# A change to a kernel

A Trainium2 kernel in raw Bass. Each change is traced through the code before it is run; then its result is given, and at the end why.

## The inputs

From the reference program:

~~~python
kernel_name = 'mk_perceiver_d2_seqx_r2_3d34b5'
~~~

The reference program's inputs, by name, type and shape:

~~~text
x: float32 [8, 64, 512]
ctx_1024: float32 [8, 1601, 512]
L0_xattn_q_w: float32 [512, 512]
L0_xattn_q_b: float32 [512]
L0_xattn_k_w: float32 [512, 512]
L0_xattn_k_b: float32 [512]
L0_xattn_v_w: float32 [512, 512]
L0_xattn_v_b: float32 [512]
L0_xattn_o_w: float32 [512, 512]
L0_xattn_o_b: float32 [512]
L0_attn_Wq: float32 [512, 1024]
L0_attn_Wk: float32 [512, 1024]
L0_attn_Wv: float32 [512, 1024]
L0_attn_Wo: float32 [1024, 512]
L0_attn_bo: float32 [512]
L0_ffn_w_gate: float32 [1408, 512]
L0_ffn_w_up: float32 [1408, 512]
L0_ffn_w_down: float32 [512, 1408]
L1_xattn_Wq: float32 [512, 512]
L1_xattn_bq: float32 [512]
L1_xattn_Wk: float32 [512, 512]
L1_xattn_bk: float32 [512]
L1_xattn_Wv: float32 [512, 512]
L1_xattn_bv: float32 [512]
L1_xattn_Wo: float32 [512, 512]
L1_xattn_bo: float32 [512]
L1_xattn_rel_k_table: float32 [65, 32]
L1_xattn_rel_v_table: float32 [65, 32]
L1_attn_ln1_g: float32 [512]
L1_attn_ln1_b: float32 [512]
L1_attn_ln2_g: float32 [512]
L1_attn_ln2_b: float32 [512]
L1_attn_time_decay: float32 [512]
L1_attn_time_first: float32 [512]
L1_attn_time_mix_k: float32 [512]
L1_attn_time_mix_v: float32 [512]
L1_attn_time_mix_r: float32 [512]
L1_attn_att_Wk: float32 [512, 512]
L1_attn_att_Wv: float32 [512, 512]
L1_attn_att_Wr: float32 [512, 512]
L1_attn_att_Wo: float32 [512, 512]
L1_attn_cm_k: float32 [512]
L1_attn_cm_r: float32 [512]
L1_attn_ffn_Wk: float32 [2048, 512]
L1_attn_ffn_Wr: float32 [512, 512]
L1_attn_ffn_Wv: float32 [512, 2048]
L1_ffn_Win: float32 [512, 64]
L1_ffn_bin_: float32 [64]
L1_ffn_W1: float32 [64, 16]
L1_ffn_b1: float32 [64, 16]
L1_ffn_W2: float32 [64, 16]
L1_ffn_b2: float32 [64]
L1_ffn_Wout: float32 [64, 512]
L1_ffn_bout: float32 [512]
~~~

## The kernel

This version passes the check below. Parts that the changes do not touch are left out, as marked.

~~~python
from contextlib import ExitStack
import numpy as np
import concourse.bass as bass
from concourse import mybir
from concourse.alu_op_type import AluOpType as ALU
ACT = mybir.ActivationFunctionType
AX = mybir.AxisListType
F32 = mybir.dt.float32
F32R = mybir.dt.float32r
U32 = mybir.dt.uint32
P = 128
B, SQ, D = 8, 64, 512
SK = 1601
TOK = B * SQ
NT = TOK // P
KC = D // P
# ... lines 17 to 26 left out
    def __init__(self, eng, sem, base=0):
        self.eng, self.sem, self.n, self.base = eng, sem, 0, base
# ... lines 29 to 36 left out
class Region:
    def __init__(self, nc, at):
        self.nc, self.at, self.placed = nc, -(-at // 32) * 32, {}
    def tensor(self, name, shape, dt=F32):
        t = self.nc.alloc_sbuf_tensor_at(name, shape, dt, offset=self.at)
        self.placed[name] = (self.at, shape)
        self.at += -(-4 * int(np.prod(shape[1:])) // 32) * 32
        return t
    def rounded(self, name):
        at, shape = self.placed[name]
        return self.nc.alloc_sbuf_tensor_at(name + "_r", shape, F32R, offset=at)
# ... lines 48 to 52 left out
class Norm:
    def __init__(self, nc, sem, s, name):
# ... lines 55 to 59 left out
        self.xt_ready = sem(name + "_xt_ready")
# ... lines 61 to 63 left out
    def apply(self, dve, t, src, dst):
        dve.wait_ge(self.rstd_ready, 2 * t + 2)
        self.nc.vector.tensor_scalar(dst[:, t, :], src[:, t, :], self.mv[:, t, 0:1], self.rstd[:, t:t + 1],
                                     ALU.subtract, ALU.mult).then_inc(self.tile_ready, 1)
    def vector(self, dve, ch, src, dst):
        for t in range(NT):
            self.moments(ch, t, src)
        for t in range(NT):
            self.apply(dve, t, src, dst)
# ... lines 73 to 78 left out
    def tensor(self, pe, t, bank, src, ident):
        pe.wait_ge(self.tile_ready, t + 1)
        for c in range(KC):
            last = self.nc.tensor.transpose(bank[:, c * P:(c + 1) * P], src[:, t, c * P:(c + 1) * P], ident)
        last.then_inc(self.transposed, 1)
    def scalar(self, act, t, bank, xt):
        act.wait_ge(self.transposed, t + 1)
        self.nc.scalar.copy(xt[:, :, t * P:(t + 1) * P], bank.rearrange("p (c n) -> p c n", c=KC)).then_inc(self.xt_ready, 1)
def linear_to_tokens(nc, bank, xt, t, w, n0, n1, chunks=KC):
    for c in range(chunks):
        last = nc.tensor.matmul(bank[:, 0:n1 - n0], xt[:, c, t * P:(t + 1) * P], w[:, c, n0:n1],
                                start=(c == 0), stop=(c == chunks - 1))
    return last
def linear_to_features(nc, bank, w, g, xt, chunks=KC):
    for c in range(chunks):
        last = nc.tensor.matmul(bank, w[:, c, g * P:(g + 1) * P], xt[:, c, :], start=(c == 0), stop=(c == chunks - 1))
    return last
class Queries:
    def __init__(self, nc, s, turned, ready):
        self.nc, self.s, self.turned, self.ready = nc, s, turned, ready
    def scalar(self, act, t):
        act.wait_ge(self.turned, t + 1)
        for h in range(4):
            rows = slice(32 * h, 32 * h + 32)
            for b in range(2):
                self.nc.scalar.copy(self.s.BQ[rows, h // 2:HP:2, 2 * t + b, (h % 2) * SQ:(h % 2 + 1) * SQ],
                                    self.s.bank(4 + t)[rows, :].rearrange("p (g b q) -> p g b q", g=KC, b=2)[:, :, b, :]).then_inc(self.ready, 1)
    def tensor(self, pe, t):
        pe.wait_ge(self.ready, 8 * (t + 1))
# ... lines 108 to 119 stand in the diff
        k_roped, q_roped, kt_ps, qt_ps = sem("k_roped"), sem("q_roped"), sem("kt_ps"), sem("qt_ps")
        kq_in = sem("kq_in")
        dv, pl, bq_zero = sem("b1_dve_step"), sem("b1_pool_step"), sem("bq0_zero")
        bank = s.bank
        def rotate(eng, ch, y, out, tmp, t):
            yv = y[:, t, :].rearrange("p (h s j) -> p h s j", s=2, j=BLOCK)
            ov = out[:, t, :].rearrange("p (h j) -> p h j", j=BLOCK)
            tv = tmp[:, :].rearrange("p (h s j) -> p h s j", s=2, j=BLOCK)
            ch.add(eng.tensor_tensor(ov, y[:, t, :].rearrange("p (h j) -> p h j", j=BLOCK),
                                     over(rope[:, 0, :], 1, 2 * NH), ALU.mult))
            ch.add(eng.tensor_tensor(tv[:, :, 0, :], yv[:, :, 1, :], over(rope[:, 1, :], 1, NH), ALU.mult))
            ch.link(eng.tensor_tensor(tv[:, :, 1, :], yv[:, :, 0, :], over(rope[:, 2, :], 1, NH), ALU.mult))
            return eng.tensor_tensor(out[:, t, :], out[:, t, :], tmp[:, :], ALU.add)
        queries = Queries(nc, s, qt_ps, sem("bq0_in"))
        block = ctx.enter_context(nc.Block())
        @block.sync
        def _(sp):
            sp.dma_start(kvx[:], s.dram["ctx64"]).then_inc(l_ctx, 16)
            sp.dma_start(w0k[:], s.dram["w0k"]).then_inc(l_wk, 16)
            sp.dma_start(s.X[:], s.dram["x"]).then_inc(l_x, 16)
            sp.dma_start(s.bias["kb"][:], s.dram["kb"].partition_broadcast(P)).then_inc(l_kb, 16)
            sp.dma_start(w0v[:], s.dram["w0v"]).then_inc(l_wv, 16)
            sp.dma_start(s.ident[:], s.dram["ident"]).then_inc(l_const, 16)
            sp.dma_start(rope[:], s.dram["rope"]).then_inc(l_const, 16)
            sp.dma_start(s.mask[:], s.dram["mask"]).then_inc(l_const, 16)
            for n in ("vb", "qb", "ob", "bo"):
                sp.dma_start(s.bias[n][:], s.dram[n].partition_broadcast(P)).then_inc(l_const, 16)
            sp.dma_start(w0q[:], s.dram["w0q"]).then_inc(l_wq, 16)
# ... lines 148 to 171 stand in the diff
            for t in range(NT):
                pe.wait_ge(q_roped, t + 1)
                for g in range(KC):
                    last = nc.tensor.transpose(bank(4 + t)[:, g * P:(g + 1) * P], rq[:, t, g * P:(g + 1) * P], s.ident[:])
# ... lines 176 to 183 stand in the diff
                               bank(t).rearrange("p (g n) -> p g n", g=KC)).then_inc(kq_in, 1)
            act.wait_ge(bq_zero, 1)
            queries.scalar(act, 0)
        @block.gpsimd
        def _(pool):
            ch = Chain(pool, pl)
            ch.link(nc.gpsimd.memset(s.half[:], -0.5))
            nc.gpsimd.memset(s.BQ[:], 0.0).then_inc(bq_zero, 1)
            for t in range(NT):
                nm.pool(pool, t)
            pool.wait_ge(l_const, 16 * 7)
            for t in range(NT):
                pool.wait_ge(kv_out, t + 1)
                rotate(nc.gpsimd, ch, yk, rk, tk, t).then_inc(k_roped, 1)
                pool.wait_ge(k_roped, t + 1)
# ... lines 199 to 214 stand in the diff
                dve.wait_ge(q_out, t + 1)
                rotate(nc.vector, ch, yq, rq, tq, t).then_inc(q_roped, 1)
                dve.wait_ge(q_roped, t + 1)
    return queries
def small_attention(nc, sem, s, name, dh, scale, mask, w_out, out_bias, prefetch, at, nm, pt_at=None, beside=None, queries=None):
    with ExitStack() as ctx:
        m = Region(nc, at)
        sb = lambda n, shape: m.tensor(name + n, shape)
        per = P // dh
        groups = NH // per
        pairs_in_group = per // 2
        sc = s.XN[:].rearrange("p a n -> p (a n)").rearrange("p (t b h k) -> p t b h k", t=2, b=2, h=HP)
        pr = s.XT[:].rearrange("p a n -> p (a n)").rearrange("p (t h b k) -> p t h b k", t=2, h=HP, b=2)
        pT = (Region(nc, pt_at) if pt_at else m).tensor(name + "pT", [P, 2, HP, P])
        oT = sb("oT", [P, groups, TOK])
        mx, sm = sb("mx", [P, 2, 2, HP]), sb("sm", [P, 2, 2, HP])
        assert m.at <= nc.sbuf_usable_end
        s_ps, s_free, shifted, exped, p_ready = (sem(name + n) for n in ("s_ps", "s_free", "shifted", "exped", "p_ready"))
        pt_ps, pt_out, o_ps, o_out, y_ps, x_done = (sem(name + n) for n in ("pt_ps", "pt_out", "o_ps", "o_out", "y_ps", "x_done"))
        xb_ready, dv = sem(name + "xb_ready"), sem(name + "dve_step")
        bank = s.bank
        block = ctx.enter_context(nc.Block())
        @block.sync
        def _(sp):
            for n, dst, src in prefetch:
                sp.dma_start(dst, src).then_inc(s.loaded[n], 16)
        @block.tensor
        def _(pe):
# ... lines 243 to 273 left out
            def project(t):
                pe.wait_ge(o_out, t + 1)
                if t >= 2:
                    pe.wait_ge(x_done, t - 1)
                linear_to_tokens(nc, bank(6 + t % 2), oT, t, s.w[w_out], 0, D, groups).then_inc(y_ps, 1)
            pe.wait_ge(s.loaded[w_out], 16)
            scores(0)
            for t in range(NT):
                if t + 1 < NT:
                    scores(t + 1)
                if t >= 1:
                    project(t - 1)
                values(t)
                context(t)
            project(NT - 1)
        @block.vector
        def _(dve):
            ch = Chain(dve, dv)
            def residual(t):
# ... lines 293 to 296 left out
                nm.moments(ch, t, s.X)
            def soften(t):
# ... lines 299 to 308 left out
                last = nc.vector.tensor_tensor(sc[:, t % 2], both, mx[:, t % 2].unsqueeze(3).broadcast_to([P, 2, HP, SQ]),
                                               ALU.subtract)
# ... lines 311 to 334 left out
            for t in range(NT - 1):
                nm.apply(dve, t, s.X, s.XN)
            residual(NT - 1)
            nm.apply(dve, NT - 1, s.X, s.XN)
        @block.scalar
        def _(act):
# ... lines 341 to 347 left out
            for t in range(NT):
# ... lines 349 to 353 left out
                nc.scalar.copy(pT[:, t % 2].rearrange("p h n -> p (h n)"),
                               s.PS[:, 2:4, :].rearrange("p b n -> p (b n)")).then_inc(pt_out, 1)
                act.wait_ge(o_ps, t + 1)
                nc.scalar.copy(oT[:, :, t * P:(t + 1) * P].rearrange("p g (b q) -> p b g q", b=2),
# ... lines 358 to 361 left out
        def _(pool):
            for t in range(NT):
                nc.gpsimd.tensor_tensor(s.X[:, t, :], s.X[:, t, :], s.bias[out_bias][:], ALU.add).then_inc(xb_ready, 1)
            for t in range(NT):
                nm.pool(pool, t)
def split_product(nc, bank, parts, chunks=KC):
    (w_hi, w_lo), (x_hi, x_lo) = parts
    k = 0
    for w, x in ((w_hi, x_hi), (w_lo, x_hi), (w_hi, x_lo)):
        for c in range(chunks):
            last = nc.tensor.matmul(bank, w(c), x(c), start=(k == 0), stop=(k == 3 * chunks - 1))
            k += 1
    return last
# ... lines 375 to 377 left out
class GateRounding:
    GRIDS = 4
    def __init__(self, nc, sem, s):
        self.nc, self.s, self.wg = nc, s, s.w["wg"]
        self.grids = Region(nc, s.xn_at).tensor("gate_grid", [P, self.GRIDS, D])
        self.loaded = [sem(f"gate_loaded{g}") for g in range(len(GATE_GROUPS))]
        self.divided, self.sized, self.added, self.rounded = (
            sem("gate_" + n) for n in ("divided", "sized", "added", "rounded"))
    def scale_of(self, r):
        return self.s.gate_scale[:, r].unsqueeze(2).broadcast_to([P, D // BLOCK, BLOCK])
    def load(self, sp):
        for g, (a, b) in enumerate(GATE_GROUPS):
            sp.dma_start(self.wg[:, a:b], self.s.dram["wg"][:, a:b]).then_inc(self.loaded[g], 16)
    def scales_of(self, dve, ch, g):
        v, (a, b) = self.nc.vector, GATE_GROUPS[g]
        dve.wait_ge(self.loaded[g], 16)
# ... lines 394 to 405 left out
    def size(self, act, r):
        act.wait_ge(self.divided, r + 1)
        if r >= self.GRIDS:
            act.wait_ge(self.rounded, r - self.GRIDS + 1)
# ... lines 410 to 412 left out
            q, grid = self.wg[:, r], self.grids[:, r % self.GRIDS]
            dve.wait_ge(self.sized, r + 1)
            self.nc.vector.scalar_tensor_tensor(q, grid, WeightRounding.GRID, q, ALU.max, ALU.add).then_inc(self.added, 1)
    def subtract(self, dve, *rows):
        for r in rows:
            q, grid = self.wg[:, r], self.grids[:, r % self.GRIDS]
            dve.wait_ge(self.added, r + 1)
            self.nc.vector.scalar_tensor_tensor(q, grid, WeightRounding.GRID, q, ALU.max, ALU.subtract).then_inc(self.rounded, 1)
    def join(self, dve, *rows):
        for r in rows:
            dve.wait_ge(self.rounded, r + 1)
            self.nc.vector.tensor_tensor(blocks(self.wg[:, r]), blocks(self.wg[:, r]), self.scale_of(r), ALU.mult)
def self_projections(nc, sem, s, nm):
    with ExitStack() as ctx:
        bq_zero = sem("bq1_zero")
        names = "k_ps k_out q_ps q_out v_ps v_out xt_hi xt_lo k_hi k_lo q_hi q_lo v_hi v_lo dve_step"
        S = {n: sem("b3_" + n) for n in names.split()}
        bank = s.bank
        m = Region(nc, s.tail)
# ... lines 432 to 438 stand in the diff
        group = lambda g: slice(g * P, (g + 1) * P)
        gate = GateRounding(nc, sem, s)
        block = ctx.enter_context(nc.Block())
        @block.sync
        def _(sp):
            gate.load(sp)
            sp.wait_ge(S["k_ps"], HP)
            sp.dma_start(s.w["w1o"][:], s.dram["w1o"]).then_inc(s.loaded["w1o"], 16)
            sp.wait_ge(S["q_ps"], HP)
            sp.dma_start(s.w["wu"][:, 0:WU_AHEAD], s.dram["wu"][:, 0:WU_AHEAD]).then_inc(s.loaded["wu"], 16)
        def to_features(pe, n, g, dst):
            pe.wait_ge(S[n + "_lo"], g + 1)
            return split_product(nc, dst, ((lambda c: hi[n][:, c, group(g)], lambda c: lo[n][:, c, group(g)]),
                                           (lambda c: xt_hi[:, c, :], lambda c: xt_lo[:, c, :])))
        @block.gpsimd
        def _(pool):
            nc.gpsimd.memset(s.BQ[:], 0.0).then_inc(bq_zero, 1)
        @block.tensor
        def _(pe):
            for t in range(NT):
                nm.tensor(pe, t, bank(t), s.XN, s.ident[:])
            pe.wait_ge(S["xt_lo"], NT)
            for g in range(HP):
                if g >= 2:
                    pe.wait_ge(S["k_out"], g - 1)
                to_features(pe, "k", g, bank(4 + g % 2)).then_inc(S["k_ps"], 1)
            for g in range(HP):
                if g >= 2:
                    pe.wait_ge(S["q_out"], 2 * (g - 1))
                to_features(pe, "q", g, bank(6 + g % 2)).then_inc(S["q_ps"], 1)
            for n in range(2 * NT):
                t, half = n // 2, slice(n % 2 * D, (n % 2 + 1) * D)
                pe.wait_ge(S["v_lo"], HP // 2 if n == 0 else HP)
                if n >= 4:
                    pe.wait_ge(S["v_out"], n - 3)
                split_product(nc, bank(n % 4), ((lambda c: xt_hi[:, c, group(t)], lambda c: xt_lo[:, c, group(t)]),
                                                (lambda c: hi["v"][:, c, half], lambda c: lo["v"][:, c, half]))).then_inc(S["v_ps"], 1)
        @block.scalar
        def _(act):
            def rounded(n, g):
                nc.scalar.copy(hi[n][:, :, group(g)], whole[n][:, :, group(g)]).then_inc(S[n + "_hi"], 1)
            act.wait_ge(s.loaded["w1k"], 16)
# ... lines 481 to 487 stand in the diff
            act.wait_ge(s.loaded["w1q"], 16)
            for g in range(HP):
                rounded("q", g)
            for r in range(GATE_ROWS):
                gate.size(act, r)
            act.wait_ge(bq_zero, 1)
            act.wait_ge(s.loaded["w1v"], 16)
            act.wait_ge(S["k_ps"], HP)
            for g in range(HP):
                rounded("v", g)
                act.wait_ge(S["q_ps"], g + 1)
                for h in range(2):
                    rows = slice(64 * h, 64 * h + 64)
                    nc.scalar.copy(s.BQ[rows, g, :, h * SQ:(h + 1) * SQ],
                                   bank(6 + g % 2)[rows, :].rearrange("p (b q) -> p b q", q=SQ)).then_inc(S["q_out"], 1)
                if 3 <= g <= 6:
                    gate.size(act, 1 + g)
            for r in range(8, IC):
                gate.size(act, r)
        @block.vector
        def _(dve):
            ch = Chain(dve, S["dve_step"])
            v = nc.vector
            def rest(n, g):
                dve.wait_ge(S[n + "_hi"], g + 1)
                v.tensor_tensor(lo[n][:, :, group(g)], whole[n][:, :, group(g)], hi[n][:, :, group(g)].bitcast(F32),
                                ALU.subtract).then_inc(S[n + "_lo"], 1)
            def key_out(g):
                dve.wait_ge(S["k_ps"], g + 1)
                v.tensor_copy(s.KT[:, g, :], bank(4 + g % 2)).then_inc(S["k_out"], 1)
            def value_out(n):
                dve.wait_ge(S["v_ps"], n + 1)
                v.tensor_copy(s.V[:, n // 2, n % 2 * D:(n % 2 + 1) * D], bank(n % 4)).then_inc(S["v_out"], 1)
# ... lines 521 to 527 stand in the diff
            key_out(1), rest("k", 5), gate.add(dve, 0, 1)
            key_out(2), rest("k", 6), gate.subtract(dve, 0, 1)
            key_out(3), rest("k", 7), gate.join(dve, 0, 1)
            key_out(4), gate.add(dve, 2, 3), gate.subtract(dve, 2)
            key_out(5), gate.subtract(dve, 3), gate.join(dve, 2, 3)
            key_out(6), rest("q", 0), rest("q", 1), rest("q", 2)
            key_out(7), rest("q", 3), rest("q", 4)
            rest("v", 0), gate.scales_of(dve, ch, 1)
            rest("v", 1), rest("q", 5), rest("q", 6)
            rest("v", 2), rest("q", 7), gate.divide(dve, 4, 5)
            rest("v", 3), gate.divide(dve, 6, 7)
            rest("v", 4), gate.add(dve, 4)
            rest("v", 5), gate.add(dve, 5), gate.subtract(dve, 4, 5)
            rest("v", 6), gate.join(dve, 4, 5), gate.add(dve, 6)
            rest("v", 7), gate.add(dve, 7), gate.subtract(dve, 6)
            value_out(0), gate.subtract(dve, 7), gate.join(dve, 6, 7)
            value_out(1), gate.scales_of(dve, ch, 2)
            value_out(2), gate.divide(dve, 8, 9, 10)
            value_out(3), gate.add(dve, 8, 9, 10)
            value_out(4), gate.subtract(dve, 8, 9, 10)
            value_out(5), gate.join(dve, 8, 9, 10)
            value_out(6), value_out(7)
class Fp4:
# ... lines 551 to 578 left out
    def complete(self, dve, ch, n, x):
# ... lines 580 to 583 left out
        ch.link(v.scalar_tensor_tensor(q, grid, self.GRID, q, ALU.max, ALU.subtract))
# ... lines 585 to 587 left out
class WeightRounding:
# ... lines 589 to 605 left out
    def vector(self, dve, ch, count):
        v = self.nc.vector
        for n in range(self.started, min(self.started + count, self.CHUNKS), 2):
            if n == 0:
                dve.wait_ge(self.s.loaded["wu"], 16)
            if n == 2:
                assert 2 * self.WIDTH <= WU_AHEAD * D
                dve.wait_ge(self.s.loaded["wu_rest"], 16)
# ... lines 614 to 626 left out
    def complete(self, dve, ch, n):
# ... lines 628 to 633 left out
        for k in pair:
            ch.add(v.scalar_tensor_tensor(q(k), grid(k), self.GRID, q(k), ALU.max, ALU.subtract))
# ... lines 636 to 641 left out
    def scalar(self, act, count):
        for n in range(self.measured, min(self.measured + count, self.CHUNKS)):
            act.wait_ge(self.divided, n + 1)
            self.nc.scalar.activation(self.grid[n % self.STAGES][:], self.q[n % self.STAGES][:], ACT.Abs,
                                      scale=self.GRID).then_inc(self.sized, 1)
            self.measured = n + 1
# ... lines 648 to 650 left out
def fp4_layer(nc, sem, s, nm, after):
    m = Region(nc, s.after_base)
# ... lines 653 to 656 left out
    assert m.at <= s.zone
    s.b6_at = m.at - wd_size
    b6 = Region(nc, s.b6_at)
    s.wq, s.raw_wk, s.raw_wv = (b6.tensor(n, [P, KC, D]) for n in ("wq", "raw_wk", "raw_wv"))
    assert b6.at <= s.zone
    s.b6_free = b6.at
    s.l_wq, s.l_wkv = sem("l_wq1"), sem("l_wkv1")
    wg, wu = s.w["wg"], s.w["wu"]
    raw = Region(nc, s.zone)
    wgT = raw.tensor("wgT", [P, KC, INNER])
    hT = raw.tensor("hT", [P, IC, TOK])
# ... lines 668 to 671 left out
    bank = s.bank
    HS = 3
    hs = [raw.tensor(f"silu_gate{r}", [P, D]) for r in range(HS)]
    assert raw.at <= nc.sbuf_usable_end
# ... lines 676 to 689 left out
    for name, j, _ in chunks:
        if name == "x":
            groups.append(([s.XN[:, j, c * P:(c + 1) * P] for c in range(KC)], s.XT[:, :, j * P:(j + 1) * P]))
# ... lines 693 to 706 left out
    with nc.Block() as block:
        @block.sync
        def _(sp):
            sp.dma_start(wd[:], s.dram["wd"]).then_inc(load_wd, 16)
            sp.wait_ge(turned_out, copied_by_scalar(ends[H0 - 1]))
            sp.dma_start(s.wq[:], s.dram["w3q"]).then_inc(s.l_wq, 16)
# ... lines 713 to 719 left out
        def _(dve):
            ch = Chain(dve, dv)
            def divide(n):
                name, j, x = chunks[n]
                if name == "x":
                    dve.wait_ge(nm.tile_ready, j + 1)
# ... lines 726 to 732 left out
            def whole(n):
# ... lines 734 to 748 left out
            whole(X0)
# ... lines 750 to 753 left out
            whole(X0 + 1), whole(X0 + 2), product(0), whole(X0 + 3), product(1), divide(D0), product(2), divide(D0 + 1)
# ... lines 755 to 763 left out
        def _(act):
            def empty(ks):
                for k in ks:
                    to = groups[k][1]
                    act.wait_ge(turned, k + 1)
                    nc.scalar.copy(to, bank(k % 2)[:, 0:to.shape[1] * P].rearrange("p (c n) -> p c n", n=P)).then_inc(turned_out, 1)
# ... lines 770 to 782 left out
        def _(pe):
# ... lines 784 to 796 left out
            for kind, k in ORDER:
# ... lines 798 to 800 left out
                elif kind == "gu":
# ... lines 802 to 807 left out
                    linear_to_tokens(nc, bank(2 + k % 2), s.XT, t, wgT, a, b).then_inc(g_ps, 1)
                    linear_to_tokens(nc, bank(4 + k % 2), s.XT, t, wuT, a, b).then_inc(u_ps, 1)
                elif kind == "down":
# ... lines 811 to 813 left out
                    linear_to_tokens(nc, bank(6 + k % 2), hT, k, wdT, 0, D, IC).then_inc(y_ps, 1)
# ... lines 815 to 819 left out
CH = 384
KT_TILES = -(-SK // P)
FIRST = SK - (KT_TILES - 1) * P
FIRST_CH = FIRST + CH
FIRST_EVEN = FIRST_CH + FIRST_CH % 2
NCH = 1 + (SK - FIRST_CH) // CH
# ... lines 826 to 867 left out
    at = [[] for _ in range(slots + 20)]
# ... lines 869 to 900 left out
def cross_attention(nc, sem, s, nm, after, after2):
    rel_scr = nc.dram_tensor("rel_scr", [B, PAIRS, P, SKEW], F32, kind="Internal").ap()
    p_scr = nc.dram_tensor("p_scr", [PAIRS, P, SKEW], F32, kind="Internal").ap()
    bank = s.bank
    m = Region(nc, s.after_base)
# ... lines 906 to 908 left out
    ctx_lo = [m.rounded(f"ctx_raw{r}") for r in range(2)]
# ... lines 910 to 916 left out
    qT = m.tensor("qT", [P, KC, TOK])
    s.YT = m.tensor("YT", [P, KC, TOK])
# ... lines 919 to 927 left out
    assert m.at <= nc.sbuf_usable_end, m.at - nc.sbuf_usable_end
    wq, raw_k, raw_v = s.wq, s.raw_wk, s.raw_wv
    l_wq, l_w = s.l_wq, s.l_wkv
    t6 = Region(nc, s.b6_free)
# ... lines 932 to 934 left out
    assert s.late_end <= e_at <= s.b6_at and t6.at <= e_at + 4 * PAIRS * SK
    wk = Region(nc, s.xn_at)
    wk_hi, wk_lo = wk.tensor("wk_hi", [P, KC, D], F32R), wk.tensor("wk_lo", [P, KC, D], F32R)
    names = ("l_small zeroed p_zeroed one_set q_ps q_out v_hi v_lo k_hi k_lo dve_step bias_ready relk_ready "
             "split_hi split_lo k_ps v_ps k_out_act k_out_dve v_out rel_ps rel_out_act rel_out_dve "
             "s_ps corrected s_out peaked exped t_ps et_out pv_done r_ps r_out inverted normed e_stored near_loaded "
             "biased y_ps added").split()
    S = {n: sem("x_" + n) for n in names}
# ... lines 943 to 946 left out
    BANK_T, BANK_O = 6, 7
# ... lines 948 to 996 left out
    with nc.Block() as block:
        @block.sync
        def _(sp):
# ... lines 1000 to 1018 left out
            for p, ba, items in PERIODS:
                if p == B:
                    sp.wait_ge(S["s_ps"], len(S_JOBS) * B)
                    sp.dma_start(s.w3o[:], s.dram["w3o"]).then_inc(s.loaded["w3o"], 16)
                    sp.dma_start(s.b3o[:], s.dram["b3o"].partition_broadcast(P)).then_inc(s.loaded["b3o"], 16)
# ... lines 1024 to 1033 left out
            for n in ("vecs", "awk", "awv", "awr", "awo", "fwr"):
                sp.dma_start(s.late[n][:], s.dram[n]).then_inc(s.loaded[n], 16)
        @block.gpsimd
        def _(pool):
# ... lines 1038 to 1040 left out
            for q in range(len(VISITS)):
# ... lines 1042 to 1048 left out
                nc.gpsimd.tensor_tensor(ctx_lo[r][:, :, 0:n], ctx_raw[r][:, :, 0:n], ctx_hi[r][:, :, 0:n].bitcast(F32),
                                        ALU.subtract).then_inc(S["split_lo"], 1)
            pool.wait_ge(s.loaded["b3o"], 16)
# ... lines 1052 to 1057 left out
        def _(pe):
            for t in range(NT):
                nm.tensor(pe, t, bank(t), s.XN, s.ident[:])
            pe.wait_ge(nm.xt_ready, NT)
            pe.wait_ge(l_wq, 16)
            for g in range(KC):
                linear_to_features(nc, bank(4 + g), wq, g, s.XT).then_inc(S["q_ps"], 1)
            def half_unit(unit, second):
                kind, q, b, c, j = unit
                n, r = NUMBER[unit], q % 2
                dst = bank(4 + n % 2)
                if not second:
# ... lines 1070 to 1074 left out
                    if q == 0:
                        pe.wait_ge(S["v_lo"], 1)
                        if kind == "k":
                            pe.wait_ge(S["k_lo"], KC)
                if kind == "k":
                    cols = (FIRST_EVEN, CH)[c > 0]
                    products = [(dst[:, 0:cols], w[:, kc, j * P:(j + 1) * P], x[:, kc, 0:cols])
                                for w, x in ((wk_hi, ctx_hi[r]), (wk_hi, ctx_lo[r]), (wk_lo, ctx_hi[r])) for kc in range(KC)]
                else:
                    k0, rows = keys_of_tile(j)
                    k0 -= keys_of_chunk(c)[0]
                    products = [(dst[0:rows, :], x[:, kc, k0:k0 + rows], w[:, kc, :])
# ... lines 1087 to 1092 left out
            def relative(b):
# ... lines 1094 to 1099 left out
                for o in range(OCT):
                    for gg in range(2):
                        for r in range(4):
                            rows = slice(32 * r, 32 * r + 32)
# ... lines 1104 to 1106 left out
            def scores(b, job):
# ... lines 1108 to 1117 left out
                for gg in range(2):
                    for r in range(4):
                        rows = slice(32 * r, 32 * r + 32)
# ... lines 1121 to 1123 left out
            def turn(b, j):
                last_batch = b == B - 1
                dst = bank((BANK_T, 0, 1)[j % 3] if last_batch else BANK_T)
# ... lines 1127 to 1141 left out
                for r in range(4):
                    last = nc.tensor.transpose(dst[0:n, r * P:(r + 1) * P], src(4 * o + r), s.ident[:])
# ... lines 1144 to 1173 left out
            def output(t):
                pe.wait_ge(s.loaded["w3o"], 16)
# ... lines 1176 to 1179 left out
                linear_to_tokens(nc, bank(2 + t % 2), s.YT, t, s.w3o, 0, D).then_inc(S["y_ps"], 1)
# ... lines 1181 to 1197 left out
        def _(act):
            for t in range(NT):
                nm.scalar(act, t, bank(t), s.XT)
            act.wait_ge(S["l_small"], 16 * 7)
            for g in range(KC):
                act.wait_ge(S["q_ps"], g + 1)
                nc.scalar.activation(qT[:, g, :], bank(4 + g), ACT.Identity, bias=bq[:, g:g + 1]).then_inc(S["q_out"], 1)
            act.wait_ge(l_w, 32)
            act.wait_ge(nm.transposed, NT)
            for g in range(KC):
                nc.scalar.copy(wk_hi[:, g], raw_k[:, g]).then_inc(S["k_hi"], 1)
# ... lines 1209 to 1216 left out
            def relative_copy(b):
# ... lines 1218 to 1220 left out
                for r in range(2):
                    nc.scalar.copy(rel_out[b % 2][:, :, r, :],
                                   bank(r)[:, 0:OCT * SKEW].rearrange("p (o k) -> p o k", o=OCT)).then_inc(S["rel_out_act"], 1)
            def turned(b, j):
# ... lines 1225 to 1230 left out
                nc.scalar.copy(ET[0:n, j % ET_RING, :], src[0:n, :]).then_inc(S["et_out"], 1)
# ... lines 1232 to 1238 left out
            def inverse_copy(b, step):
                act.wait_ge(S["r_ps"], 2 * b + step + 1)
                if step == 0:
                    nc.scalar.copy(inverse_rows[:], bank(BANK_T)[0:PAIRS, 0:P]).then_inc(S["r_out"], 1)
                else:
                    if b >= 1:
                        act.wait_ge(S["normed"], b)
                    nc.scalar.copy(spread[:], bank(BANK_T)[:, 0:OCT * P]).then_inc(S["r_out"], 1)
# ... lines 1247 to 1261 left out
        def _(dve):
# ... lines 1263 to 1265 left out
            v.tensor_copy(wv_hi[:], raw_v[:]).then_inc(S["v_hi"], 1)
            dve.wait_ge(S["v_hi"], 1)
            v.tensor_tensor(wv_lo[:], raw_v[:], wv_hi[:].bitcast(F32), ALU.subtract).then_inc(S["v_lo"], 1)
# ... lines 1269 to 1273 left out
            ch.add(v.tensor_tensor(relk[:, 0:SKEW - 1], relk[:, 0:SKEW - 1],
                                   relk[:, SKEW - 1:SKEW].broadcast_to([P, SKEW - 1]), ALU.subtract))
            ch.link(v.tensor_tensor(relv[:].rearrange("p (h d) -> p h d", h=2), relv[:].rearrange("p (h d) -> p h d", h=2),
                                    over(tv_last[0:EDGE, 0:DH], 1, 2), ALU.subtract))
            dve.wait_ge(S["bias_ready"], KC)
            v.memset(relk[:, SKEW - 1:SKEW], 0.0).then_inc(S["relk_ready"], 1)
            for g in range(KC):
                dve.wait_ge(S["k_hi"], g + 1)
                v.tensor_tensor(wk_lo[:, g], raw_k[:, g], wk_hi[:, g].bitcast(F32), ALU.subtract).then_inc(S["k_lo"], 1)
# ... lines 1283 to 1305 left out
            def score_copies(b, job):
# ... lines 1307 to 1317 left out
                if b == 0 and job == 0:
# ... lines 1319 to 1321 left out
                    dve.wait_ge(S["k_lo"], KC)
# ... lines 1323 to 1373 left out
def late_weights(nc, s):
    m = Region(nc, s.after_base)
# ... lines 1376 to 1382 left out
    s.b8 = Region(nc, nc.sbuf_usable_end // 32 * 32 - 4 * HC * KC * P)
    s.fwk_at = s.b8.at
    s.fwk = s.b8.tensor("fwk", [P, HC, KC, P])
def cross_output(nc, sem, s, nm, nm2):
    last = NT - 1
# ... lines 1388 to 1390 left out
    with nc.Block() as block:
        @block.sync
        def _(sp):
            sp.dma_start(s.fwk[:], s.dram["fwk"]).then_inc(s.loaded["fwk"], 16)
        @block.tensor
        def _(pe):
            linear_to_tokens(nc, out, s.YT, last, s.w3o, 0, D).then_inc(y_ps, 1)
        @block.gpsimd
        def _(pool):
            nm.pool(pool, last)
            nm2.pool(pool, last)
        @block.vector
        def _(dve):
# ... lines 1404 to 1407 left out
            nm.moments(ch, last, s.X)
            nm.apply(dve, last, s.X, s.x0)
            dve.wait_ge(nm.tile_ready, NT)
# ... lines 1411 to 1416 left out
class Turned:
# ... lines 1418 to 1420 left out
    def tensor(self, pe, nm):
        s = self.s
        pe.wait_ge(nm.tile_ready, NT)
        for c in range(KC):
            for t in range(NT):
                last = self.nc.tensor.transpose(s.bank(c)[:, t * P:(t + 1) * P], s.XN[:, t, c * P:(c + 1) * P], s.ident[:])
            last.then_inc(self.turned, 1)
    def scalar(self, act, xa):
        for c in range(KC):
            act.wait_ge(self.turned, c + 1)
            self.nc.scalar.activation(xa[:, c, :, 1:], self.s.bank(c).rearrange("p (b q) -> p b q", b=B), ACT.Identity,
                                      bias=self.bias[:, c:c + 1], scale=self.gain[:, c:c + 1]).then_inc(self.ready, 1)
    def pool(self, pool, xa, diff):
        self.nc.gpsimd.memset(xa[:, :, :, 0:1], 0.0).then_inc(self.diff, 1)
        pool.wait_ge(self.diff, 1)
        for c in range(KC):
            pool.wait_ge(self.ready, c + 1)
            self.nc.gpsimd.tensor_tensor(diff[:, c], xa[:, c, :, 1:], xa[:, c, :, 0:SQ], ALU.subtract).then_inc(self.diff, 1)
# ... lines 1439 to 1444 left out
def time_mix(nc, sem, s, nm, after):
    m = Region(nc, s.after_aw)
# ... lines 1447 to 1454 left out
    over_xn = Region(nc, s.xn_at)
# ... lines 1456 to 1458 left out
    assert m.at <= s.fwk_at, m.at - s.fwk_at
# ... lines 1460 to 1462 left out
    names = ("mixed k_ps v_ps r_ps k_in v_in gate_in pads dve_step decay_exp biases top_done rectified "
             "exps num_pool den_part num_part den_ps num_ps inverted gated y_ps x_done").split()
    S = {n: sem("b9_" + n) for n in names}
    bank = s.bank
    row = lambda ap: ap.rearrange("p b q -> p (b q)")
    with nc.Block() as block:
        @block.tensor
        def _(pe):
            tr.tensor(pe, nm)
            flat = lambda x, c: x[:, c].rearrange("p b q -> p (b q)")
            split = lambda x: x.rearrange("p (b q) -> p b q", b=B)
            pe.wait_ge(s.loaded["awk"], 16)
# ... lines 1475 to 1481 left out
            pe.wait_ge(s.loaded["awv"], 16)
# ... lines 1483 to 1485 left out
            pe.wait_ge(s.loaded["awr"], 16)
# ... lines 1487 to 1494 left out
            def add_den(o):
# ... lines 1496 to 1499 left out
                add(split(bank(4 + o % 2)), den[:, o % 2], p2[:, o]).then_inc(S["den_ps"], 1)
            def add_num(o):
# ... lines 1502 to 1505 left out
                add(split(bank(6 + o % 2)), num[:, o], out_now[:, o, :, 1:]).then_inc(S["num_ps"], 1)
# ... lines 1507 to 1509 left out
            pe.wait_ge(s.loaded["awo"], 16)
# ... lines 1511 to 1518 left out
        def _(act):
            act.wait_ge(s.loaded["vecs"], 16)
            nc.scalar.activation(wpos[:], vec("decay"), ACT.Exp).then_inc(S["decay_exp"], 1)
            tr.scalar(act, xa)
            split = lambda b: b.rearrange("p (b q) -> p b q", b=B)
            for o in range(KC):
                act.wait_ge(S["k_ps"], o + 1)
                nc.scalar.copy(kp[:, o, :, 1:], split(bank(4 + o))).then_inc(S["k_in"], 1)
            act.wait_ge(S["biases"], 1)
            for o in range(KC):
# ... lines 1529 to 1538 left out
                nc.scalar.copy(vp[:, o, :, 1:], split(bank(o))).then_inc(S["v_in"], 1)
            for o in range(KC):
                act.wait_ge(S["r_ps"], o + 1)
                nc.scalar.activation(gate[:, o], split(bank(o)), ACT.Sigmoid).then_inc(S["gate_in"], 1)
# ... lines 1543 to 1555 left out
        def _(dve):
            ch = Chain(dve, S["dve_step"])
            v = nc.vector
            dve.wait_ge(s.loaded["vecs"], 16)
# ... lines 1560 to 1568 left out
            def exponents(o):
# ... lines 1570 to 1572 left out
                v.tensor_tensor(step_of_k[:, o], kp[:, o, :, 1:], top[:, o, :, 0:SQ], ALU.subtract).then_inc(S["top_done"], 1)
# ... lines 1574 to 1600 left out
def channel_mix(nc, sem, s, nm, after):
    m = Region(nc, s.after_x0)
    vec = lambda n: s.vecs[:, VECS.index(n), :]
    fwk = s.fwk
    fwk_lo, fwk_hi = s.b8.rounded("fwk"), m.tensor("fwk_hi", [P, HC, KC, P], F32R)
# ... lines 1606 to 1609 left out
    fwv_lo = m.rounded("fwv")
    xa, diff = m.tensor("xa2", [P, KC, B, PADDED]), m.tensor("diff2", [P, KC, B, SQ])
    xr, gate = m.tensor("xr2", [P, KC, B, SQ]), m.tensor("gate2", [P, NT, D])
    over = Region(nc, s.xn_at)
    xk, xk_hi = over.tensor("xk2", [P, KC, B, SQ]), over.tensor("xk2_hi", [P, KC, B, SQ], F32R)
    xk_lo = over.rounded("xk2")
    y, one = xr, m.tensor("one2", [P, 1])
    s.kan = {n: m.tensor(n, shape) for n, shape in (("win", [P, KC, P]), ("wout", [P, D]), ("kan", [P, 3 * KAN_I // 2 + 2]), ("bout", [P, D]))}
    assert m.at <= s.fwk_at, m.at - s.fwk_at
    tr = Turned(nc, sem, s, "b10_", vec, "ln2_g", "ln2_b")
    S = {n: sem("b10_" + n) for n in ("l_v mixed k_hi k_lo x_hi x_lo h_ps relu squared h_hi h_lo one v_split r_ps gate_in kv_ps "
                                      "x_sum x_done dve_step").split()}
    bank = s.bank
    flat = lambda x: x.rearrange("p c b q -> p c (b q)")
    AHEAD = 4
    with nc.Block() as block:
        @block.sync
        def _(sp):
            sp.dma_start(fwv[:], s.dram["fwv"]).then_inc(S["l_v"], 16)
            for n, t in s.kan.items():
                src = s.dram[n].partition_broadcast(P) if n == "bout" else s.dram[n]
                sp.dma_start(t[:], src).then_inc(s.loaded["kan"], 16)
        @block.gpsimd
        def _(pool):
# ... lines 1634 to 1637 left out
            for g in range(HC):
                nc.gpsimd.tensor_tensor(fwv_hi[:, g], fwv[:, g], one[:].broadcast_to([P, D]), ALU.mult).then_inc(S["v_split"], 1)
                pool.wait_ge(S["v_split"], 2 * g + 1)
                nc.gpsimd.tensor_tensor(fwv_lo[:, g], fwv[:, g], fwv_hi[:, g].bitcast(F32), ALU.subtract).then_inc(S["v_split"], 1)
# ... lines 1642 to 1646 left out
        def _(pe):
            tr.tensor(pe, nm)
            pe.wait_ge(s.loaded["fwr"], 16)
# ... lines 1650 to 1656 left out
            pe.wait_ge(S["x_lo"], KC)
            for g in range(HC):
                pe.wait_ge(S["k_lo"], g + 1)
# ... lines 1660 to 1669 left out
            for t in range(NT):
# ... lines 1671 to 1677 left out
                last.then_inc(S["kv_ps"], 1)
        @block.scalar
        def _(act):
            tr.scalar(act, xa)
            act.wait_ge(s.loaded["fwk"], 16)
            def key_weights(g):
                nc.scalar.copy(fwk_hi[:, g], fwk[:, g]).then_inc(S["k_hi"], 1)
# ... lines 1685 to 1692 left out
            for c in range(KC):
                act.wait_ge(S["mixed"], KC + c + 1)
                nc.scalar.copy(xk_hi[:, c], xk[:, c]).then_inc(S["x_hi"], 1)
# ... lines 1696 to 1711 left out
        def _(dve):
            ch = Chain(dve, S["dve_step"])
            v = nc.vector
            def key_weights(g):
                dve.wait_ge(S["k_hi"], g + 1)
                v.tensor_tensor(fwk_lo[:, g], fwk[:, g], fwk_hi[:, g].bitcast(F32), ALU.subtract).then_inc(S["k_lo"], 1)
            def rest_of_hidden(g):
                dve.wait_ge(S["squared"], g + 1)
                v.tensor_tensor(hidden_lo[:, g], hidden[:, g], hidden_hi[:, g].bitcast(F32), ALU.subtract).then_inc(S["h_lo"], 1)
# ... lines 1721 to 1725 left out
            for c in range(KC):
                dve.wait_ge(S["x_hi"], c + 1)
                v.tensor_tensor(xk_lo[:, c], xk[:, c], xk_hi[:, c].bitcast(F32), ALU.subtract).then_inc(S["x_lo"], 1)
# ... lines 1729 to 1735 left out
            for t in range(NT):
                out = flat(y[:])[:, t]
                dve.wait_ge(S["kv_ps"], t + 1)
# ... lines 1739 to 1745 left out
def kan_layer(nc, sem, s, nm):
    HALF = KAN_I // 2
    m = Region(nc, s.after_x0)
    win, wout, bout = s.kan["win"], s.kan["wout"], s.kan["bout"]
    kan = s.kan["kan"]
    loaded = s.loaded["kan"]
    w1, b1, w2 = kan[:, 0:HALF], kan[:, HALF:2 * HALF], kan[:, 2 * HALF:3 * HALF]
    unit, inner, acc = m.tensor("unit", [P, TOK]), m.tensor("inner", [P, 3, TOK]), m.tensor("acc", [P, TOK])
    S = {n: sem("b11_" + n) for n in "u_ps unit inner acc xb y_ps x_done stored".split()}
    bank = s.bank
    with nc.Block() as block:
# ... lines 1757 to 1763 left out
        def _(pool):
            pool.wait_ge(loaded, 64)
# ... lines 1766 to 1768 left out
        def _(pe):
            for t in range(NT):
                nm.tensor(pe, t, bank(t), s.XN, s.ident[:])
            pe.wait_ge(nm.xt_ready, NT)
            pe.wait_ge(loaded, 64)
            linear_to_features(nc, bank(4), win, 0, s.XT).then_inc(S["u_ps"], 1)
# ... lines 1775 to 1778 left out
        def _(act):
            for t in range(NT):
                nm.scalar(act, t, bank(t), s.XT)
# ... lines 1782 to 1793 left out
                    nc.vector.tensor_scalar(acc[:], inner[:, 0, :], w2[:, 0:1], kan[:, 3 * HALF + 1:3 * HALF + 2],
                                            ALU.mult, ALU.add).then_inc(S["acc"], 1)
                else:
                    dve.wait_ge(S["acc"], i)
                    nc.vector.scalar_tensor_tensor(acc[:], inner[:, i % 3, :], w2[:, i:i + 1], acc[:], ALU.mult, ALU.add).then_inc(S["acc"], 1)
            for t in range(NT):
                dve.wait_ge(S["xb"], t + 1)
                dve.wait_ge(S["y_ps"], t + 1)
                nc.vector.tensor_tensor(s.X[:, t, :], s.X[:, t, :], bank(t), ALU.add).then_inc(S["x_done"], 1)
class Shared:
    pass
def perceiver_kernel(nc, dram, out):
    s = Shared()
    s.dram, s.out = dram, out
    with ExitStack() as kept:
        sem = lambda name: kept.enter_context(nc.semaphore(name))
        s.PS = kept.enter_context(nc.psum_tensor("PS", [P, 8, D], F32))
        s.bank = lambda i: s.PS[:, i, :]
        m = Region(nc, nc.sbuf_base)
# ... lines 1813 to 1818 stand in the diff
        s.after_base, s.kept = m.at, m
        s.w, s.loaded = {}, {}
        for n in ("w0o", "w1q", "w1k", "w1v", "w1o", "wu", "wu_rest", "vecs", "awk", "awv", "awr", "awo", "fwk", "fwr", "kan",
                  "w3o", "b3o"):
            s.loaded[n] = sem("loaded_" + n)
# ... lines 1824 to 1830 stand in the diff
        s.BQ = m.tensor("BQ", [P, HP, B, P])
        s.zone = m.at
        for n in ("w1k", "w1q", "w1v"):
            s.w[n] = m.tensor(n, [P, KC, 2 * D])
        s.tail = m.at
        early = Region(nc, s.zone)
        s.w["w1o"] = early.tensor("w1o", [P, HP, D])
        early = Region(nc, s.zone + 4 * NT * INNER)
        s.w["wu"] = early.tensor("wu", [P, IC, D])
        step = nc.alloc_semaphore
        norm = lambda name: Norm(nc, sem, s, name)
        n1, n2, n3, n4, n5, n6, n7 = (norm(f"n{k}") for k in range(1, 8))
        with nc.cleanup_on_exit():
            queries = local_projections(nc, step, s)
            small_attention(nc, step, s, "a0_", 32, 32 ** -0.5, True, "w0o", "ob", [(n, s.w[n][:], dram[n]) for n in ("w1k", "w1q", "w1v")],
                            s.tail, n1, queries=queries)
            self_projections(nc, step, s, n1)
            rounding = WeightRounding(nc, step, early, s)
            small_attention(nc, step, s, "a1_", 64, 64 ** -0.5, False, "w1o", "bo",
                            [("wu_rest", s.w["wu"][:, WU_AHEAD:], dram["wu"][:, WU_AHEAD:])], early.at, n2, s.bias_at, rounding)
# ... lines 1851 to 1860 left out
def layouts(i):
# ... lines 1862 to 1866 left out
    a = {
        "x": by_chunk(i["x"].reshape(TOK, D)),
# ... lines 1869 to 1874 left out
        "ctx64": by_chunk(ctx[:, :SQ].reshape(TOK, D).T),
        "w0k": by_chunk(i["L0_xattn_k_w"].T), "w0v": by_chunk(i["L0_xattn_v_w"].T),
        "w0q": by_chunk(i["L0_xattn_q_w"].T), "w0o": by_chunk(i["L0_xattn_o_w"].T),
# ... lines 1878 to 1882 left out
    whole = ctx_t[..., FIRST_CH:].reshape(B, P, KC, NCH - 1, CH).transpose(0, 3, 1, 2, 4)
    rel = lambda n: np.clip(np.arange(n) - (SQ - 1), -REL, REL) + REL
    tk, tv = i["L1_xattn_rel_k_table"], i["L1_xattn_rel_v_table"]
    a |= {
        "ctx": whole, "ctx_first": np.pad(ctx_t[..., :FIRST_CH], ((0, 0), (0, 0), (0, 0), (0, FIRST_EVEN - FIRST_CH))),
# ... lines 1888 to 1922 left out
~~~

## The check

Each version is built for the chip and then run in the instruction-level simulator with its race detector on. The run must end, and the outputs must be finite and agree with the reference within bounds. A version can fail by a data race, a semaphore race, a deadlock, NaN or inf, wrong values, a read of memory that it has not written, or a refusal by the build. The simulator fills memory that was never written with NaN and refuses most reads of bytes that still belong to an earlier tile. The race detector takes semaphore waits and drains, with what follows from them, as order. Queue order serves between TensorE's matmuls and transposes, except in the row-tile case below; on another engine it does not order a compute instruction's write after an earlier compute instruction's read, whatever the distance. It also counts as data races, when nothing orders them, two engines on one PSUM bank and 32-partition quadrant, reads included; two matmuls from different row tiles of one tiling mode into one bank and quadrant; and two Pool instructions in which different Q7 cores both read or both write the same 16 partitions, the cores being counted from each operand's start partition. A wait on an engine's compute instruction covers its earlier compute instructions. Most reads of SBUF or PSUM bytes last written under another tensor's name are refused, padding included.

## Change 1, to the kernel above

~~~diff
--- before.py
+++ after.py
@@ -108,12 +108,21 @@
 def local_projections(nc, sem, s):
     with ExitStack() as ctx:
         nm = Norm(nc, sem, s, "n0")
-        sb = Region(nc, s.zone).tensor
+        zone = Region(nc, s.zone)
+        sb = zone.tensor
         yk, rk, tk = sb("yk", [P, NT, D]), sb("rk", [P, NT, D]), sb("tk", [P, D])
         yq, rq, tq = sb("yq", [P, NT, D]), sb("rq", [P, NT, D]), sb("tq", [P, D])
         kvx = sb("kvx", [P, KC, TOK])
         w0k, w0v, w0q = sb("w0k", [P, KC, D]), sb("w0v", [P, KC, D]), sb("w0q", [P, KC, D])
         rope = sb("rope", [P, 3, BLOCK])
+        spare = Region(nc, s.w1o_at)
+        hi = {"x": sb("kvx_hi", [P, KC, TOK], F32R), "k": sb("w0k_hi", [P, KC, D], F32R),
+              "v": spare.tensor("w0v_hi", [P, KC, D], F32R), "q": spare.tensor("w0q_hi", [P, KC, D], F32R)}
+        assert zone.at <= nc.sbuf_usable_end and spare.at <= s.bias_at
+        whole = {"x": kvx, "k": w0k, "v": w0v, "q": w0q}
+        lo = {"x": zone.rounded("kvx"), "k": zone.rounded("w0k"), "v": zone.rounded("w0v"), "q": zone.rounded("w0q")}
+        xt_hi = hi["x"]
+        S = {n: sem("b1_" + n) for n in "x_hi x_lo k_hi k_lo v_hi v_lo q_hi q_lo xt_hi xt_lo".split()}
         l_const, l_kb, l_x, l_ctx = sem("l_const"), sem("l_kb"), sem("l_x"), sem("l_ctx")
         l_wk, l_wv, l_wq = sem("l_wk0"), sem("l_wv0"), sem("l_wq0")
         kv_ps, kv_out, q_ps, q_out = sem("kv_ps"), sem("kv_out"), sem("q_ps"), sem("q_out")
@@ -148,24 +157,38 @@
             sp.dma_start(s.w["w0o"][:], s.dram["w0o"]).then_inc(s.loaded["w0o"], 16)
         @block.tensor
         def _(pe):
-            pe.wait_ge(l_ctx, 16)
-            pe.wait_ge(l_wk, 16)
-            for t in range(NT):
-                linear_to_tokens(nc, bank(t), kvx, t, w0k, 0, D).then_inc(kv_ps, 1)
-            pe.wait_ge(l_wv, 16)
-            for t in range(NT):
-                linear_to_tokens(nc, bank(4 + t), kvx, t, w0v, 0, D).then_inc(kv_ps, 1)
+            tile = lambda t: slice(t * P, (t + 1) * P)
+            for c in range(KC):
+                pe.wait_ge(S["x_hi"], c + 1)
+                pe.wait_ge(S["k_hi"], c + 1)
+                for t in range(NT):
+                    nc.tensor.matmul(bank(t), hi["x"][:, c, tile(t)], hi["k"][:, c, :], start=(c == 0), stop=False)
+            pe.wait_ge(S["x_lo"], KC)
+            pe.wait_ge(S["k_lo"], KC)
+            for t in range(NT):
+                for x, w in ((lo["x"], hi["k"]), (hi["x"], lo["k"])):
+                    for c in range(KC):
+                        last = nc.tensor.matmul(bank(t), x[:, c, tile(t)], w[:, c, :], start=False,
+                                                stop=(w is lo["k"] and c == KC - 1))
+                last.then_inc(kv_ps, 1)
+            def project(dst, x_hi, x_lo, n, t):
+                return split_product(nc, dst, ((lambda c: x_hi[:, c, tile(t)], lambda c: x_lo[:, c, tile(t)]),
+                                               (lambda c: hi[n][:, c, :], lambda c: lo[n][:, c, :])))
+            pe.wait_ge(S["v_lo"], KC)
+            for t in range(NT):
+                project(bank(4 + t), hi["x"], lo["x"], "v", t).then_inc(kv_ps, 1)
             pe.wait_ge(l_const, 16 * 7)
             for t in range(NT):
                 pe.wait_ge(kv_out, t + 1)
                 nm.tensor(pe, t, bank(t), s.XN, s.ident[:])
-            pe.wait_ge(l_wq, 16)
-            for t in range(NT):
-                pe.wait_ge(nm.xt_ready, t + 1)
+            pe.wait_ge(S["q_lo"], KC)
+            for t in range(NT):
+                pe.wait_ge(S["xt_lo"], t + 1)
                 pe.wait_ge(kv_out, NT + t + 1)
-                linear_to_tokens(nc, bank(4 + t), s.XT, t, w0q, 0, D).then_inc(q_ps, 1)
+                project(bank(4 + t), xt_hi, s.xt_lo, "q", t).then_inc(q_ps, 1)
             for t in range(NT):
                 pe.wait_ge(k_roped, t + 1)
+                pe.wait_ge(S["xt_lo"], t + 1)
                 for g in range(KC):
                     last = nc.tensor.transpose(bank(t)[:, g * P:(g + 1) * P], rk[:, t, g * P:(g + 1) * P], s.ident[:])
                 last.then_inc(kt_ps, 1)
@@ -176,8 +199,13 @@
                 last.then_inc(qt_ps, 1)
         @block.scalar
         def _(act):
-            for t in range(NT):
-                nm.scalar(act, t, bank(t), s.XT)
+            for n, loaded in (("x", l_ctx), ("k", l_wk), ("v", l_wv), ("q", l_wq)):
+                act.wait_ge(loaded, 16)
+                for c in range(KC):
+                    nc.scalar.copy(hi[n][:, c], whole[n][:, c]).then_inc(S[n + "_hi"], 1)
+            for t in range(NT):
+                act.wait_ge(nm.transposed, t + 1)
+                nc.scalar.copy(xt_hi[:, :, t * P:(t + 1) * P], bank(t).rearrange("p (c n) -> p c n", c=KC)).then_inc(S["xt_hi"], 1)
             for t in range(NT):
                 act.wait_ge(kt_ps, t + 1)
                 nc.scalar.copy(s.KT[:, 0:KC, t * P:(t + 1) * P],
@@ -199,16 +227,27 @@
         @block.vector
         def _(dve):
             ch = Chain(dve, dv)
+            def rest(n):
+                for c in range(KC):
+                    dve.wait_ge(S[n + "_hi"], c + 1)
+                    nc.vector.tensor_tensor(lo[n][:, c], whole[n][:, c], hi[n][:, c].bitcast(F32), ALU.subtract).then_inc(S[n + "_lo"], 1)
+            rest("x"), rest("k")
             dve.wait_ge(l_x, 16)
             nm.vector(dve, ch, s.X, s.XN)
+            rest("v")
             dve.wait_ge(l_kb, 16)
             for t in range(NT):
                 dve.wait_ge(kv_ps, t + 1)
                 nc.vector.tensor_tensor(yk[:, t, :], bank(t), s.bias["kb"][:], ALU.add).then_inc(kv_out, 1)
+            rest("q")
             dve.wait_ge(l_const, 16 * 7)
             for t in range(NT):
                 dve.wait_ge(kv_ps, NT + t + 1)
                 nc.vector.tensor_tensor(s.V[:, t, 0:D], bank(4 + t), s.bias["vb"][:], ALU.add).then_inc(kv_out, 1)
+            for t in range(NT):
+                dve.wait_ge(S["xt_hi"], t + 1)
+                nc.vector.tensor_tensor(s.xt_lo[:, :, t * P:(t + 1) * P], bank(t).rearrange("p (c n) -> p c n", c=KC),
+                                        xt_hi[:, :, t * P:(t + 1) * P].bitcast(F32), ALU.subtract).then_inc(S["xt_lo"], 1)
             for t in range(NT):
                 dve.wait_ge(q_ps, t + 1)
                 nc.vector.tensor_tensor(yq[:, t, :], bank(4 + t), s.bias["qb"][:], ALU.add).then_inc(q_out, 1)
@@ -432,7 +471,7 @@
         wk_hi, wq_hi = m.tensor("w1k_hi", [P, KC, 2 * D], F32R), m.tensor("w1q_hi", [P, KC, 2 * D], F32R)
         wv_hi = wk_hi
         xt_hi = Region(nc, s.bias_at).tensor("xt1_hi", [P, KC, TOK], F32R)
-        xt_lo = s.kept.rounded("XT")
+        xt_lo = s.xt_lo
         whole = {n: s.w["w1" + n] for n in "kqv"}
         hi = {"k": wk_hi, "q": wq_hi, "v": wv_hi}
         lo = {n: s.kept.rounded("w1" + n) for n in "kqv"}
@@ -481,7 +520,7 @@
             for g in range(2):
                 rounded("k", g)
             for t in range(NT):
-                nm.scalar(act, t, bank(t), s.XT)
+                act.wait_ge(nm.transposed, t + 1)
                 nc.scalar.copy(xt_hi[:, :, group(t)], bank(t).rearrange("p (c n) -> p c n", c=KC)).then_inc(S["xt_hi"], 1)
             for g in range(2, HP):
                 rounded("k", g)
@@ -521,7 +560,7 @@
             rest("k", 0), rest("k", 1)
             for t in range(NT):
                 dve.wait_ge(S["xt_hi"], t + 1)
-                v.tensor_tensor(xt_lo[:, :, group(t)], s.XT[:, :, group(t)], xt_hi[:, :, group(t)].bitcast(F32),
+                v.tensor_tensor(xt_lo[:, :, group(t)], bank(t).rearrange("p (c n) -> p c n", c=KC), xt_hi[:, :, group(t)].bitcast(F32),
                                 ALU.subtract).then_inc(S["xt_lo"], 1)
             rest("k", 2), rest("k", 3), gate.scales_of(dve, ch, 0), gate.divide(dve, 0, 1)
             key_out(0), rest("k", 4), gate.divide(dve, 2, 3)
@@ -1813,6 +1852,7 @@
         s.X = m.tensor("X", [P, NT, D])
         s.xn_at = m.at
         s.XN, s.XT = m.tensor("XN", [P, NT, D]), m.tensor("XT", [P, KC, TOK])
+        s.xt_lo = m.rounded("XT")
         s.ident = m.tensor("ident", [P, P])
         s.stats, s.mv = m.tensor("stats", [P, NT, 6]), m.tensor("mean_var", [P, NT, 2])
         s.rstd, s.half = m.tensor("rstd", [P, NT]), m.tensor("half", [P, NT])
@@ -1824,7 +1864,8 @@
         s.w["w0o"] = Region(nc, m.at).tensor("w0o", [P, KC, D])
         s.w["wg"] = m.tensor("wg", [P, IC, D])
         s.gate_scale, s.gate_inverse = m.tensor("gate_scale", [P, IC, D // BLOCK]), m.tensor("gate_inverse", [P, GATE_ROWS, D // BLOCK])
-        s.bias_at = m.at
+        s.w1o_at = s.after_base + 4 * KC * D
+        m.at = s.bias_at = max(m.at, s.w1o_at + 2 * 4 * KC * D)
         s.bias = {n: m.tensor("bias_" + n, [P, D]) for n in ("kb", "vb", "qb", "ob", "bo")}
         s.mask = m.tensor("mask", [P, SQ])
         s.KT, s.V = m.tensor("KT", [P, HP, TOK]), m.tensor("V", [P, NT, 2 * D])
~~~

### Trace

**Step 1. The hunks.**
- `local_projections` head: a `zone` region replaces the bare allocator. Added are `kvx_hi`, `w0k_hi` (in zone), `w0v_hi`, `w0q_hi` (in `spare` at `s.w1o_at`), F32R aliases `kvx_r`, `w0k_r`, `w0v_r`, `w0q_r`, and ten semaphores. `xt_hi` is `hi["x"]`.
- Tensor block: K goes to banks 0-3, V to 4-7, Q to 4-7, now as three-term products. There are waits on `x_hi`, `k_hi`, the `_lo` semaphores and `xt_lo`.
- Scalar block: 16 hi copies, then `xt_hi` from banks 0-3. `nm.scalar` is removed.
- Vector block: `rest` for x, k, v, q, and a loop writing `s.xt_lo` from bank t.
- `self_projections`: `xt_lo = s.xt_lo`. The copy to XT is removed, and the low part is taken from the bank.
- `perceiver_kernel`: `s.xt_lo` is created, `s.w1o_at` is added, `bias_at` is raised.

**Step 2. Does `spare` overlap anything live in the first block?** `after_base` is `m.at`, and w0o sits there with 4·512·4 = 8192 bytes. `w1o_at = after_base + 8192`, so spare covers +8192 to +24576. wg is 11·2048 = 22528 bytes (rows to 10 are used), and gate_scale is 11·32·4 = 1408 if BLOCK is 16, which the rope view (16 heads · 2 · 16 = 512) gives. Four gate_inverse rows add 512, giving 24448. The `max` makes bias_at +24576, so the biases start exactly at the end of spare. wg is loaded only in `self_projections`, a later block. The region is disjoint from w0o and from the biases.

**Step 3. Does it fit?** Bytes from the base: X, XN, XT 24576; ident 512; stats 96; mv 32; rstd and half 32 each: 25280. Adding 24576 gives 49856; biases 10240, mask 256, KT 16384, V 16384, BQ 32768 bring zone to 125888. Zone holds yk, rk, tk, yq, rq, tq 36864; kvx and three weights 32768; rope 192; two hi tensors 16384: 86208. The end is 212096 past `sbuf_base`. The Trainium skill's SBUF page leaves about 208 KiB, 212992 bytes, per partition after the scratch. The margin is 896 bytes, which holds if the base adds no more than that above the scratch. In `self_projections`, tail is zone + 49152 = 175040, and two 16384-byte hi tensors end at 207808. Later regions at zone move by only 128 bytes.

**Step 4. Can the in-place low parts damage a read?** ACT runs `nc.scalar.copy(hi[n][:, c], whole[n][:, c])`, incrementing `n_hi` per c. DVE waits `c + 1`, then reads kvx chunk c and writes `kvx_r` on the same bytes. For c = 0, ACT's chunk 0 read is complete at x_hi 1; for c = 3 the value is 4. No other engine reads `whole`. PE reads `lo["x"]` and `lo["k"]` only after `x_lo` and `k_lo` reach 4, under the name that DVE wrote. Both sides are F32R, and hi is produced as F32R by ACT. DVE's operands all start at partition 0.

**Step 5. The K product.** At c = 0 PE issues `start=True` into banks 0, 1, 2, 3; c = 1..3 accumulate. The groups are open together, but in four banks, so no zero region is shared. Then per t, eight more matmuls with `start=False`; the last has `w is lo["k"] and c == 3`. kv_ps reaches 1..4. The sum is hi·hi + lo·hi + hi·lo. `project` hands x as the stationary pair and w as the moving pair: twelve matmuls, `start` at k = 0, `stop` at k = 11. The lambdas are called before t moves on.

**Step 6. Is `kvx_hi` overwritten while still read?** ACT writes `xt_hi`, the same tensor, after `nm.transposed >= t + 1`. The PE queue holds K, then V, then transposes, so a completed transpose covers every V matmul reading `hi["x"]`; the PSUM page says matmuls complete in program order. DVE's `rest("x")` also reads it: PE passed `x_lo >= 4` before those transposes, so that read is behind ACT's wait too. A partial overwrite at t = 0 touches no live columns.

**Step 7. Banks 0-3 afterwards.** DVE reads bank t for yk and increments kv_out; PE transposes into bank t after `kv_out >= t + 1`. ACT reads it, incrementing xt_hi; DVE reads the bank after `xt_hi >= t + 1`, so the two readers do not meet. PE next writes bank t with rk after `pe.wait_ge(S["xt_lo"], t + 1)`. Q writes bank 4 + t after `kv_out >= NT + t + 1`, so V's evacuation is finished. The subtraction has one PSUM input and one SBUF input, legal on VectorE.

**Step 8. Does any engine wait in a cycle?** ACT needs only DMA loads for its 16 copies. DVE: x, k, norm, v, yk (needs K), q, V, xt_lo, yq. PE's V needs `v_lo`, issued on DVE before yk, so no wait on V precedes it. Transposes need kv_out 1..4 and tile_ready, both earlier on DVE. DVE's V loop needs kv_ps 5..8, which PE issues before transposing. DVE's xt_lo loop needs transposes that depend on none of it. PE's Q needs q_lo, also earlier. The order closes.

**Step 9. Removed `nm.scalar` and xt_ready.** The local wait on `nm.xt_ready` is gone with it. In `self_projections` PE waits `S["xt_lo"]`, and no printed line there waits on n1's xt_ready. There ACT now waits transposed itself, then copies; DVE reads bank t after `xt_hi >= t + 1`. PE reuses bank 0 for V only behind xt_lo 4 and `v_lo`, so both reads are over.

**Step 10. Names over XT.** In the first block DVE writes XT_r and PE reads XT_r. `small_attention` views `s.XT` as `pr` for its probabilities; its writing lines are left out. `self_projections` writes XT_r again before PE reads it. `m.rounded("XT")` replaces the only printed earlier creation of that alias.

**Step 11. Semaphores.** Ten more come from `nc.alloc_semaphore`. Each is incremented by one engine. A rough sum over the printed names, with Norm and the FP4 parts guessed, comes near 250 if none is returned, against the 256 on the core, of which some are reserved. The exact total cannot be formed here.

**Step 12. Weighing.** No order, bank or value fault was found. The remaining risks are resources: 896 bytes of SBUF and the semaphore count, both ending in a build refusal. The riskiest new access is ACT writing `xt_hi` over `kvx_hi`, closed by `act.wait_ge(nm.transposed, t + 1)` behind PE's earlier `pe.wait_ge(S["x_lo"], KC)`. The forecast is a pass.

Verdict before the run: it passes the check (chance of passing: 77 in 100).

### Result

The version passed the check. It also gave the right result on a Trainium2 chip.

## Why change 1 passed

A near version failed with a data race:

~~~text
RaceCondition: Single-core race (core 0)
WRITE(w0v_hi_89) without proper synchronization with prior op WRITE(w0o_58) that updates loaded_w0o to 16, but this WRITE only waited on loaded_w0o >= 0. The prior op is SDMA packets on HWDGE queue of SP (qSPDynamicHW) engines 0,1,2,3,4,5,6,7,8,9,10,11,12,13,14,15 (#13 on engine 0).
Prior Instruction I-111 :  SP DMACopy out=[dt.float32@w0o_58_set:[[2048, 128], [1, 2048]]] in=[dt.float32@in_w0o_set:[[2048, 128], [1, 2048]]] queue=qSPDynamicHW mode=Copy oob_is_err=True cce_op=AluOpType.bypass single_packet=False ant_dge_precooked=True  update:S[loaded_w0o]+=16
[cut]
~~~

From that version to this one:

~~~diff
--- before.py
+++ after.py
@@ -1865,5 +1865,6 @@
         s.w["wg"] = m.tensor("wg", [P, IC, D])
         s.gate_scale, s.gate_inverse = m.tensor("gate_scale", [P, IC, D // BLOCK]), m.tensor("gate_inverse", [P, GATE_ROWS, D // BLOCK])
-        s.bias_at, s.w1o_at = m.at, m.at - 2 * 4 * KC * D
+        s.w1o_at = s.after_base + 4 * KC * D
+        m.at = s.bias_at = max(m.at, s.w1o_at + 2 * 4 * KC * D)
         s.bias = {n: m.tensor("bias_" + n, [P, D]) for n in ("kb", "vb", "qb", "ob", "bo")}
         s.mask = m.tensor("mask", [P, SQ])
~~~

The easiest place to break was the home of `w0v_hi` and `w0q_hi`. `spare` is carved out of the bytes right behind `w0o`, which SP loads in the same block with only `loaded_w0o` to signal it. ACT's copies into `hi["v"]` never wait on that semaphore, so only disjoint addresses keep them apart.

The code's sizes decide it. `w0o` covers 8192 bytes from `after_base`. `wg` (22528), `gate_scale` (1408) and `gate_inverse` (512) bring `m.at` to `after_base` + 24448. The near version set `s.w1o_at` to `m.at - 2 * 4 * KC * D`, which is +8064, so the first 128 bytes of `w0v_hi` lay on the end of `w0o`. The message names that pair: WRITE(w0v_hi_89) against WRITE(w0o_58), waiting only on `loaded_w0o >= 0`.

This version starts `spare` at `s.after_base + 4 * KC * D` (+8192), and `m.at = s.bias_at = max(...)` raises the biases by 128 bytes to +24576, where `spare` ends. `wg` shares bytes with `spare` but is loaded only in the later `self_projections`.

The other reuse, `xt_hi` over `kvx_hi`, holds by `act.wait_ge(nm.transposed, t + 1)`: the transposes follow the V matmuls on TensorE, and the PSUM page says matmuls complete in program order.

The trace in hindsight. Step 2 decided it: its 8192, 24448 and 24576 are exactly the figures that separate this version from the near one. Steps 4 to 8 close the in-place low parts, the bank handovers and the wait order. Step 11's semaphore total near 250 rested on a guess for Norm and the FP4 parts. Step 10 left the left-out writes through `pr` open. Step 3 left open what the base adds. The pass settles that the build found room in SBUF and enough semaphores, and that the checker refused no read of the XT bytes.

To carry over. When a change places new tensors over a region reserved for later use, add up in bytes where that region's early occupants end, and check that any DMA into them in the same block is either disjoint from the new writes or waited on.
